# A change to a kernel

A Trainium2 kernel in raw Bass. Each change is traced through the code before it is run; then its result is given, and at the end why.

## The inputs

From the reference program:

~~~python
kernel_name = 'mk_perceiver_d1_seqx_r2_06c047'
~~~

The reference program's inputs, by name, type and shape:

~~~text
x: float32 [2, 128, 512]
ctx_1024: float32 [2, 2048, 512]
L0_xattn_Wq: float32 [512, 512]
L0_xattn_bq: float32 [512]
L0_xattn_Wk: float32 [512, 512]
L0_xattn_bk: float32 [512]
L0_xattn_Wv: float32 [512, 512]
L0_xattn_bv: float32 [512]
L0_xattn_Wo: float32 [512, 512]
L0_xattn_bo: float32 [512]
L0_attn_wq: float32 [512, 512]
L0_attn_bq: float32 [512]
L0_attn_wk: float32 [512, 512]
L0_attn_bk: float32 [512]
L0_attn_wv: float32 [512, 512]
L0_attn_bv: float32 [512]
L0_attn_wo: float32 [512, 512]
L0_attn_bo: float32 [512]
L0_attn_gamma: float32 [512]
L0_attn_beta: float32 [512]
L0_ffn_W_router: float32 [512, 4]
L0_ffn_W1: float32 [4, 512, 2048]
L0_ffn_b1: float32 [4, 2048]
L0_ffn_Wo: float32 [2048, 512]
L0_ffn_bo: float32 [512]
L0_ffn_ln_gamma: float32 [512]
L0_ffn_ln_beta: float32 [512]
~~~

## The kernel

This version passes the check below. Parts that the changes do not touch are left out, as marked.

~~~python
from contextlib import ExitStack
import concourse.bass as bass
from concourse import mybir
F32 = mybir.dt.float32
F32R = mybir.dt.float32r
ALU = mybir.AluOpType
ACT = mybir.ActivationFunctionType
AX = mybir.AxisListType
P = 128
KB = 1024
EPS = 1e-5
EPS_FFN = 1e-12
def perceiver_block(nc, a, out):
    B, T, D = a["x"].shape
    S = a["ctxT"].shape[0] // B * a["ctxT"].shape[3]
    H = 16
    DH = D // H
    KT = D // P
    HPG = P // DH
    G = H // HPG
    CH = a["ctxT"].shape[3]
    C = S // CH
    JT = CH // P
    NKT = S // P
    TOK = B * T
    E = a["W_router"].shape[2]
    I = a["W1"].shape[2]
    IT = I // P
    IC = I // CH
    NW1 = E * KT
    SCALE = float(DH) ** -0.5
    NH2 = B * H
    TPH = T // H
    G2 = NH2 // HPG
    assert G == JT and T == P and TPH * H == P and KT == G and IC * B == 8
    with ExitStack() as ctx:
        base = -(-nc.sbuf_base // 32) * 32
        ctx.enter_context(nc.sbuf_tensor("arena", [P, (207 * KB) // 4], F32))
        def at(name, shape, dtype, kb):
            return nc.alloc_sbuf_tensor_at(name, shape, dtype, offset=base + int(kb * KB))
        def sem(name):
            return ctx.enter_context(nc.semaphore(name))
# ... lines 43 to 48 left out
        ctxH = [at(f"ctxH{c}", [P, KT, CH], F32R, 32 + 8 * c) for c in range(C)]
        ctxL = [at(f"ctxL{c}", [P, KT, CH], F32R, 64 + 8 * c) for c in range(C)]
        raw = [at(f"raw{c}", [P, KT, CH], F32, 64 + 8 * c) for c in range(C)]
        V = at("V", [P, NKT, D], F32, 96)
        Pm = at("Pm", [P, HPG, S], F32, 128)
        PT = at("PT", [P, 2, HPG, JT, T], F32, 160)
        Kr = at("Kr", [P, C, CH], F32, 176)
        x = at("x_sb", [P, B, D], F32, 192)
        qT = at("qT", [P, G, TOK], F32, 196)
        attnT = at("attnT", [P, G, TOK], F32, 200)
        ident = at("ident", [P, P], F32, 204)
        RT = at("RT", [P, T], F32, 204.5)
        rexp = at("rexp", [P, HPG, DH], F32, 205)
# ... lines 62 to 86 left out
        KM = at("KM", [P, G2, HPG, P], F32, 136)
# ... lines 88 to 104 left out
        def cols(n):
            col[0] += n
            assert col[0] <= 384
            return small[:, col[0] - n:col[0]]
        NLN = 5 * B
# ... lines 110 to 115 left out
        bias3 = cols(3 * G).rearrange("p (k g) -> p k g", k=3)
        mx = cols(2 * HPG * C).rearrange("p (k h c) -> p k h c", k=2, h=HPG)
        den = cols(B * H).rearrange("p (n h) -> p n h", h=HPG)
        recip = cols(HPG)
# ... lines 120 to 127 left out
        ps = ctx.enter_context(nc.psum_tensor("ps", [P, 8, CH], F32))
        T_BANKS = (4, 5)
        K_BANK, PV_BANK = 6, 7
        QKV_BANKS = (4, 5, 6, 7, 0, 1)
        QK2_BANKS = (2, 0)
        CT_BANKS = (2, 0)
        NP = B * G
        NOT_YET = 3.0e38
        x_in, wq_in, wk_in, wv_in, bias_in = (sem(n) for n in ("x_in", "wq_in", "wk_in", "wv_in", "bias_in"))
        raw_in = [sem(f"raw_in{c}") for c in range(C)]
# ... lines 138 to 144 left out
        ctx_hi, ctx_split, ctx_hi1, ctx_split1 = sem("ctx_hi"), sem("ctx_split"), sem("ctx_hi1"), sem("ctx_split1")
        k_mm, k_done = sem("k_mm"), sem("k_done")
        v_mm, v_act, v_dve = sem("v_mm"), sem("v_act"), sem("v_dve")
        s_mm, s_done = sem("s_mm"), sem("s_done")
        exp_done, t_mm = sem("exp_done"), sem("t_mm")
        pt_act, pt_dve = sem("pt_act"), sem("pt_dve")
        pv_mm, rexp_done, r_mm, r_copied, o_done = (
            sem(n) for n in ("pv_mm", "rexp_done", "r_mm", "r_copied", "o_done"))
        dve_step = sem("dve_step")
# ... lines 154 to 166 left out
        qkv_dram = nc.dram_tensor("qkv_dram", [B, 3, T, D], F32, kind="Internal").ap()
        c_dram = nc.dram_tensor("c_dram", [B, T, D], F32, kind="Internal").ap()
# ... lines 169 to 173 left out
        def _(sp):
            sp.dma_start(wk_raw[:], a["xWk"]).then_inc(wk_in, 16)
            sp.dma_start(raw[0][:], a["ctxT"][0]).then_inc(raw_in[0], 16)
            sp.dma_start(bias3, a["bias3"]).then_inc(bias_in, 16)
            sp.dma_start(wv_raw[:], a["xWv"]).then_inc(wv_in, 16)
            sp.dma_start(x[:], a["x"].rearrange("b t d -> t b d")).then_inc(x_in, 16)
            sp.dma_start(wq[:], a["xWq"]).then_inc(wq_in, 16)
            for c in range(1, C):
                sp.dma_start(raw[c][:], a["ctxT"][c]).then_inc(raw_in[c], 16)
            for c in range(C):
                sp.wait_ge(k_mm, C * (G - 1) + c + 1)
                sp.dma_start(raw[c][:], a["ctxT"][C + c]).then_inc(raw_in[c], 16)
            sp.wait_ge(v_mm, B * C * JT)
            sp.dma_start(wo[:], a["xWo"]).then_inc(wo_in, 16)
            sp.dma_start(wq2[:], a["wq"]).then_inc(wqkv2_in, 16)
            sp.wait_ge(k_mm, NP * C)
            sp.dma_start(wk2[:], a["wk"]).then_inc(wqkv2_in, 16)
            sp.dma_start(wv2[:], a["wv"]).then_inc(wqkv2_in, 16)
            sp.dma_start(wo2[:], a["wo"]).then_inc(wo2_in, 16)
            w1_v = a["W1"].rearrange("e (k p) i -> (e k) p i", p=P)
            for n in range(2):
                sp.dma_start(w1raw[n][:], w1_v[n]).then_inc(w1_in[n], 16)
            sp.wait_ge(s_mm, NP * C * HPG)
            for n in range(2):
                sp.dma_start(rowsA[:, n, :], a["rows"][n:n + 1, :].to_broadcast([P, D])).then_inc(rowsA_in, 16)
            sp.dma_start(wr[:], a["W_router"]).then_inc(wr_in, 16)
            sp.wait_ge(pv_mm, NP * C)
            for n in range(8):
                sp.dma_start(rows[:, n, :], a["rows"][2 + n:3 + n, :].to_broadcast([P, D])).then_inc(rows_in, 16)
            for b in range(B):
                sp.wait_ge(qkv_ready, 3 * (b + 1))
                sp.dma_start(qkv_by_token[b], qkvn[:, b, :, :]).then_inc(qkv_out[b], 16)
                sp.wait_ge(qkv_out[b], 16)
                sp.dma_start(qkvp[:, b, :, :, :], qkv_by_position[b]).then_inc(qkv_in[b], 16)
            sp.dma_start(b1raw[:], a["b1"]).then_inc(b1_in, 16)
            for b in range(B):
                sp.wait_ge(c2_ready, b + 1)
                sp.dma_start(c_by_position[b], c2[b][:]).then_inc(c2_out[b], 16)
                sp.wait_ge(c2_out[b], 16)
                sp.dma_start(cn[:, b, :], c_dram[b]).then_inc(c2_in[b], 16)
            for n in range(2, NW1):
                sp.wait_ge(w1_split, n - 1)
                sp.dma_start(w1raw[n % 2][:], w1_v[n]).then_inc(w1_in[n % 2], 16)
                if n == 3:
                    sp.wait_ge(o2_mm, B)
                    sp.wait_ge(b1_split, 2)
                    sp.dma_start(woF[:], a["ffn_Wo"]).then_inc(woF_in, 16)
            for b in range(B):
                sp.wait_ge(out_ready, b + 1)
                sp.dma_start(out[b], u[:, b, :]).then_inc(stored, 16)
            sp.wait_ge(stored, 16 * B)
        @block.gpsimd
        def _(pool):
            pool.memset(ident[:], 0.0).then_inc(ident_done, 1)
            pool.memset(minus_half, -0.5).then_inc(half_done, 1)
            for e in range(E):
                pool.memset(order[:, e:e + 1], float(E - e)).then_inc(half_done, 1)
            pool.wait_ge(ident_done, 1)
            pool.affine_select(out=ident[:], in_=ident[:], compare_op=ALU.not_equal, fill=1.0, base=0,
                               pattern=[[-1, P]], channel_multiplier=1).then_inc(ident_done, 1)
            def rsqrt(n):
                pool.wait_ge(half_done, 1 + E)
                pool.wait_ge(var_done, n + 1)
                pool.tensor_tensor(rstd[:, n:n + 1], vareps[:, n:n + 1], minus_half, ALU.pow).then_inc(rstd_done, 1)
            for b in range(B):
                rsqrt(b)
            pool.wait_ge(v_mm, C * JT)
            for c in range(C):
                pool.wait_ge(raw_in[c], 32)
                pool.tensor_copy(ctxH[c][:], raw[c][:]).then_inc(ctx_hi1, 1)
                pool.wait_ge(ctx_hi1, c + 1)
                pool.tensor_tensor(ctxL[c][:], raw[c][:], ctxH[c][:].bitcast(F32), ALU.subtract).then_inc(ctx_split1, 1)
            pool.wait_ge(pv_mm, NP * C)
            pool.memset(KM[:], 0.0).then_inc(km_zero, 1)
            pool.wait_ge(km_zero, 1)
            for n in range(B, NLN):
                rsqrt(n)
        @block.scalar
        def _(act):
            act.wait_ge(wv_in, 16)
            act.copy(wvH[:], wv_raw[:]).then_inc(wv_hi, 1)
            def values(b, c, j):
                n = (b * C + c) * JT + j
                act.wait_ge(v_mm, n + 1)
                if b:
                    act.wait_ge(pv_mm, G * C)
                act.copy(V[:, c * JT + j, :], ps[:, T_BANKS[j % 2], :]).then_inc(v_act, 1)
            def exponentials(p, i):
                act.wait_ge(s_done, (p * C + C - 1) * HPG + i + 1)
                act.activation(Pm[:, i, :], Pm[:, i, :], ACT.Exp, bias=mx[:, p % 2, i, C - 1:C], scale=-1.0,
                               accum_out=den[:, p, i:i + 1]).then_inc(exp_done, 1)
            def probs_T(p, c, i):
                act.wait_ge(t_mm, (p * C + c) * HPG + i + 1)
                if p * C + c >= 2:
                    act.wait_ge(pv_mm, p * C + c - 1)
                act.copy(PT[:, c % 2, i, :, :].rearrange("p k t -> p (k t)"),
                         ps[:, T_BANKS[i % 2], :]).then_inc(pt_act, 1)
            def reciprocals_T(p):
                act.wait_ge(r_mm, p + 1)
                if p:
                    act.wait_ge(o_done, 2 * p)
                act.copy(RT[:], ps[:, PV_BANK, P:2 * P]).then_inc(r_copied, 1)
# ... lines 276 to 282 left out
            for m in range(G):
                act.wait_ge(q_mm, m + 1)
                act.activation(qT[:, m, :], ps[:, (m + 2) % 4, 0:TOK], ACT.Identity, bias=bqs[:, m:m + 1],
                               scale=SCALE).then_inc(q_done, 1)
            for c in range(1, C):
                for j in (0, 2):
                    values(0, c, j)
            for p in range(1, NP + 1):
                late = p >= 2 and p != G + 1
                if p == G + 1:
                    n = [(c, j) for c in range(C) for j in (0, 2)]
                    for i in range(HPG):
                        exponentials(p - 1, i)
                        values(1, *n[i])
                    for c, j in n[HPG:]:
                        values(1, c, j)
                else:
                    exponentials(p - 1, 0)
                    exponentials(p - 1, 1)
                    if late:
                        reciprocals_T(p - 2)
                    exponentials(p - 1, 2)
                probs_T(p - 1, 0, 0)
                probs_T(p - 1, 0, 1)
                if p != G + 1:
                    exponentials(p - 1, 3)
                probs_T(p - 1, 0, 2)
                for c in range(1, C):
                    for i in range(3):
                        probs_T(p - 1, c, i)
                if p == G:
                    reciprocals_T(p - 1)
            reciprocals_T(NP - 1)
            def transposed(dst, sem_in, b, bank, sem_out):
                act.wait_ge(sem_in, b + 1)
                act.copy(dst[:, :, b * T:(b + 1) * T],
                         ps[:, bank, :].rearrange("p (k t) -> p k t", k=KT)).then_inc(sem_out, 1)
# ... lines 320 to 357 left out
        def _(dve):
            steps = [0]
            def step(ins):
                steps[0] += 1
                ins.then_inc(dve_step, 1)
                dve.wait_ge(dve_step, steps[0])
# ... lines 364 to 371 left out
            def split(c):
                dve.wait_ge(raw_in[c], 16)
                dve.tensor_copy(ctxH[c][:], raw[c][:]).then_inc(ctx_hi, 1)
                dve.wait_ge(ctx_hi, c + 1)
                dve.tensor_tensor(ctxL[c][:], raw[c][:], ctxH[c][:].bitcast(F32), ALU.subtract).then_inc(ctx_split, 1)
            def keys(p, c):
                n = p * C + c
                dve.wait_ge(k_mm, n + 1)
                if p:
                    dve.wait_ge(s_mm, (n - C + 1) * HPG)
                dve.tensor_scalar(Kr[:, c, :], ps[:, K_BANK, :], bias3[:, 1, p % G:p % G + 1], None,
                                  ALU.add).then_inc(k_done, 1)
            def values(b, c, j):
                n = (b * C + c) * JT + j
                dve.wait_ge(v_mm, n + 1)
                if b:
                    dve.wait_ge(pv_mm, G * C)
                dve.tensor_copy(V[:, c * JT + j, :], ps[:, T_BANKS[j % 2], :]).then_inc(v_dve, 1)
            def negative_scores(p, c):
                for i in range(HPG):
                    n = (p * C + c) * HPG + i
                    dve.wait_ge(s_mm, n + 1)
                    if p:
                        dve.wait_ge(t_mm, n - C * HPG + 1)
                    if c:
                        dve.wait_ge(s_done, n - HPG + 1)
                    dve.tensor_scalar(Pm[:, i, c * CH:(c + 1) * CH], ps[:, i, :], -1.0,
                                      mx[:, p % 2, i, c - 1:c] if c else NOT_YET, ALU.mult, ALU.min,
                                      accum_out=mx[:, p % 2, i, c:c + 1]).then_inc(s_done, 1)
            def probs_T(p, c):
                dve.wait_ge(t_mm, (p * C + c) * HPG + HPG)
                if p * C + c >= 2:
                    dve.wait_ge(pv_mm, p * C + c - 1)
                dve.tensor_copy(PT[:, c % 2, HPG - 1, :, :].rearrange("p k t -> p (k t)"),
                                ps[:, T_BANKS[1], :]).then_inc(pt_dve, 1)
            def reciprocals(p):
                dve.wait_ge(exp_done, HPG * (p + 1))
                dve.reciprocal(recip, den[:, p, :]).then_inc(rexp_done, 1)
                dve.wait_ge(rexp_done, 2 * p + 1)
                if p:
                    dve.wait_ge(r_mm, p)
                dve.tensor_copy(rexp[:], recip.rearrange("p (h o) -> p h o", o=1).to_broadcast([P, HPG, DH]))\
                   .then_inc(rexp_done, 1)
            def outputs(p):
                b, g = divmod(p, G)
                dst = attnT[:, g, b * T:(b + 1) * T]
                dve.wait_ge(r_copied, p + 1)
                dve.wait_ge(pv_mm, C * (p + 1))
                dve.tensor_tensor(dst, ps[:, PV_BANK, 0:T], RT[:], ALU.mult).then_inc(o_done, 1)
                dve.wait_ge(o_done, 2 * p + 1)
                dve.tensor_scalar(dst, dst, bias3[:, 2, g:g + 1], None, ALU.add).then_inc(o_done, 1)
            dve.wait_ge(wk_in, 16)
            step(dve.tensor_copy(wkH[:], wk_raw[:]))
            dve.tensor_tensor(wkL[:], wk_raw[:], wkH[:].bitcast(F32), ALU.subtract).then_inc(wk_split, 1)
            split(0)
            dve.wait_ge(wv_hi, 1)
            dve.tensor_tensor(wvL[:], wv_raw[:], wvH[:].bitcast(F32), ALU.subtract).then_inc(wv_split, 1)
            dve.wait_ge(bias_in, 16)
            keys(0, 0)
            dve.tensor_scalar(bqs, bias3[:, 0, :], SCALE, None, ALU.mult).then_inc(bq_scaled, 1)
            dve.wait_ge(x_in, 16)
            for b in range(B):
                statistics(x[:, b, :], EPS, b)
# ... lines 435 to 439 left out
            negative_scores(0, 0)
            for c in range(1, C):
                keys(0, c)
                if c + 1 < C:
                    split(c + 1)
                for j in (1, 3):
                    values(0, c, j)
                negative_scores(0, c)
            for p in range(1, NP + 1):
                late = p >= 2 and p != G + 1
                if late:
                    reciprocals(p - 2)
                if p < NP:
                    keys(p, 0)
                    keys(p, 1)
                if late:
                    outputs(p - 2)
                if p < NP:
                    keys(p, 2)
                for c in range(C):
                    probs_T(p - 1, c)
                    if p < NP:
                        negative_scores(p, c)
                        if c == 1:
                            keys(p, 3)
                if p == G:
                    reciprocals(p - 1)
                    outputs(p - 1)
                    for c in range(C):
                        for j in (1, 3):
                            values(1, c, j)
            reciprocals(NP - 1)
# ... lines 472 to 475 left out
            for b in range(B):
# ... lines 477 to 599 left out
        def _(pe):
# ... lines 601 to 604 left out
            def product(dst, pairs):
                for n, (l, r) in enumerate(pairs):
                    mm = pe.matmul(dst, l, r, start=(n == 0), stop=(n == len(pairs) - 1))
                return mm
            def keys(p, c):
                b, g = divmod(p, G)
                if b:
                    pe.wait_ge(ctx_split1, c + 1)
                else:
                    pe.wait_ge(ctx_split, c + 1)
                if p * C + c:
                    pe.wait_ge(k_done, p * C + c)
                f = slice(g * P, (g + 1) * P)
                product(ps[:, K_BANK, :], [(w[:, k, f], t[:, k, :]) for k in range(KT)
                                           for w, t in ((wkH, ctxH[c]), (wkL, ctxH[c]), (wkH, ctxL[c]))]).then_inc(k_mm, 1)
            def values(b, c, j):
                n = (b * C + c) * JT + j
                if j % 2 == 0 and n > 1:
                    pe.wait_ge(v_act, n // 2)
                if j % 2 and n > 1:
                    pe.wait_ge(v_dve, n // 2)
                if b and c == 0 and j < 2:
                    pe.wait_ge(pt_act, 3 * C * G)
                    pe.wait_ge(pt_dve, C * G)
                t = slice(j * P, (j + 1) * P)
                product(ps[:, T_BANKS[j % 2], :], [(l[:, k, t], w[:, k, :]) for k in range(KT)
                                                   for l, w in ((ctxH[c], wvH), (ctxH[c], wvL), (ctxL[c], wvH))])\
                    .then_inc(v_mm, 1)
            def scores(p, c):
                n = p * C + c
                b, g = divmod(p, G)
                pe.wait_ge(k_done, n + 1)
                for i in range(HPG):
                    q = slice(DH * i, DH * (i + 1))
                    if n:
                        pe.wait_ge(s_done, (n - 1) * HPG + i + 1)
                    pe.matmul(ps[:, i, :], qT[q, g, b * T:(b + 1) * T], Kr[q, c, :], start=True, stop=True)\
                        .then_inc(s_mm, 1)
            def probs_T(p, c, i):
                pe.wait_ge(exp_done, HPG * p + i + 1)
                n = p * C + c
                if i == 0 and n:
                    pe.wait_ge(pt_act, 3 * n)
                if i == 1 and n:
                    pe.wait_ge(pt_dve, n)
                if i >= 2:
                    pe.wait_ge(pt_act, 3 * n + i - 1)
                for j in range(JT):
                    last = pe.transpose(ps[:, T_BANKS[i % 2], j * P:(j + 1) * P],
                                        Pm[:, i, c * CH + j * P:c * CH + (j + 1) * P], ident[:])
                last.then_inc(t_mm, 1)
            def weighted_values(p, c):
                n = p * C + c
                pe.wait_ge(pt_act, 3 * (n + 1))
                pe.wait_ge(pt_dve, n + 1)
                if c == 0 and p:
                    pe.wait_ge(o_done, 2 * p)
                g = p % G
                for j in range(JT):
                    for i in range(HPG):
                        q = slice(DH * i, DH * (i + 1))
                        last = pe.matmul(ps[q, PV_BANK, 0:T], V[:, c * JT + j, (HPG * g + i) * DH:(HPG * g + i + 1) * DH],
                                         PT[:, c % 2, i, j, :], start=(c == 0 and j == 0),
                                         stop=(c == C - 1 and j == JT - 1))
                last.then_inc(pv_mm, 1)
            def reciprocals_T(p):
                pe.wait_ge(rexp_done, 2 * (p + 1))
                pe.matmul(ps[:, PV_BANK, P:2 * P], rexp[:].rearrange("p h d -> p (h d)"), ident[:],
                          start=True, stop=True).then_inc(r_mm, 1)
            pe.wait_ge(wk_split, 1)
            keys(0, 0)
# ... lines 676 to 688 left out
            scores(0, 0)
            for c in range(1, C):
                keys(0, c)
                for j in range(JT):
                    values(0, c, j)
                scores(0, c)
            for p in range(1, NP + 1):
                more = p < NP
                late = p >= 2 and p != G + 1
                if more:
                    keys(p, 0)
                if late:
                    weighted_values(p - 2, C - 1)
                    reciprocals_T(p - 2)
                if more:
                    keys(p, 1)
                if p == 1 or p == G + 1:
                    pe.wait_ge(v_act, p // G * 2 * C + 2 * C)
                    pe.wait_ge(v_dve, p // G * 2 * C + 2 * C)
                for c in range(C):
                    probs_T(p - 1, c, 0)
                    probs_T(p - 1, c, 1)
                    if c == 0 and more:
                        keys(p, 2)
                    if c:
                        weighted_values(p - 1, c - 1)
                    probs_T(p - 1, c, 2)
                    probs_T(p - 1, c, 3)
                    if more:
                        scores(p, c)
                        if c == 1:
                            keys(p, 3)
                if p == G:
                    weighted_values(p - 1, C - 1)
                    reciprocals_T(p - 1)
                    for c in range(C):
                        for j in range(JT):
                            values(1, c, j)
            weighted_values(NP - 1, C - 1)
            reciprocals_T(NP - 1)
            pe.wait_ge(wo_in, 16)
            pe.wait_ge(o_done, 2 * NP)
            pe.wait_ge(s_done, NP * C * HPG)
# ... lines 732 to 851 left out
ROWS = ("L0_xattn_bo", "L0_attn_bq", "L0_attn_bk", "L0_attn_bv", "L0_attn_bo", "L0_attn_beta", "L0_attn_gamma",
        "L0_ffn_bo", "L0_ffn_ln_beta", "L0_ffn_ln_gamma")
def kernel(**inputs):
# ... lines 855 to 858 left out
    B, T, D = v["x"].shape
    CH = 512
# ... lines 861 to 876 left out
    for name, t in laid.items():
        t = np.ascontiguousarray(t)
        arrays["in_" + name] = t
        aps[name] = nc.dram_tensor("in_" + name, t.shape, mybir.dt.from_np(t.dtype), kind="ExternalInput").ap()
    out = nc.dram_tensor("out_dram", (B, T, D), F32, kind="ExternalOutput").ap()
# ... lines 882 to 885 left out
~~~

## The check

Each version is built for the chip and then run in the instruction-level simulator with its race detector on. The run must end, and the outputs must be finite and agree with the reference within bounds. A version can fail by a data race, a semaphore race, a deadlock, NaN or inf, wrong values, a read of memory that it has not written, or a refusal by the build. The simulator fills memory that was never written with NaN and refuses most reads of bytes that still belong to an earlier tile.

## Change 1, to the kernel above

~~~diff
--- before.py
+++ after.py
@@ -50,15 +50,19 @@
         ctxL = [at(f"ctxL{c}", [P, KT, CH], F32R, 64 + 8 * c) for c in range(C)]
         raw = [at(f"raw{c}", [P, KT, CH], F32, 64 + 8 * c) for c in range(C)]
         V = at("V", [P, NKT, D], F32, 96)
-        Pm = at("Pm", [P, HPG, S], F32, 128)
-        PT = at("PT", [P, 2, HPG, JT, T], F32, 160)
-        Kr = at("Kr", [P, C, CH], F32, 176)
+        NS = 7
+        Sm = [at(f"Sm{n}", [P, HPG, JT, T], F32, 128 + 8 * n) for n in range(NS)]
+        Kr = at("Kr", [P, 2, CH], F32, 184)
+        run = at("run", [P, HPG, T], F32, 188)
+        mb = at("mb", [P, HPG, T], F32, 190)
+        acc = at("acc", [P, HPG, T], F32, 192)
+        tmp = at("tmp", [P, HPG, T], F32, 194)
         x = at("x_sb", [P, B, D], F32, 192)
         qT = at("qT", [P, G, TOK], F32, 196)
         attnT = at("attnT", [P, G, TOK], F32, 200)
         ident = at("ident", [P, P], F32, 204)
         RT = at("RT", [P, T], F32, 204.5)
-        rexp = at("rexp", [P, HPG, DH], F32, 205)
+        ones = at("ones", [P, DH], F32, 205)
         small = at("small", [P, 384], F32, 205.5)
         wq = at("wq", [P, KT, D], F32, 160)
         xn = at("xn", [P, B, D], F32, 168)
@@ -114,9 +118,7 @@
         minus_half = cols(1)
         bqs = cols(G)
         bias3 = cols(3 * G).rearrange("p (k g) -> p k g", k=3)
-        mx = cols(2 * HPG * C).rearrange("p (k h c) -> p k h c", k=2, h=HPG)
-        den = cols(B * H).rearrange("p (n h) -> p n h", h=HPG)
-        recip = cols(HPG)
+        mq = cols(HPG)
         mx2 = cols(NH2)
         recip2 = cols(NH2)
         logit = cols(B * E).rearrange("p (b e) -> p b e", b=B)
@@ -132,7 +134,19 @@
         QK2_BANKS = (2, 0)
         CT_BANKS = (2, 0)
         NP = B * G
-        NOT_YET = 3.0e38
+        NCH = NP * C
+        LAG = 6
+        M_BANK, DEN_BANK = T_BANKS
+        V1_SLOT = (G - 1) * C + LAG + 1
+        POOLED = (0, 1, 3, 4, 5, 6)
+        def pooled(n):
+            return n // C in POOLED and n % C < C - 1
+        def denominator(p):
+            return ps[:, PV_BANK, P:2 * P] if p in POOLED else ps[:, DEN_BANK, 0:T]
+        def sums_through(n):
+            return sum(pooled(k) for k in range(n + 1))
+        def sums_before(p):
+            return sum(q < p for q in POOLED)
         x_in, wq_in, wk_in, wv_in, bias_in = (sem(n) for n in ("x_in", "wq_in", "wk_in", "wv_in", "bias_in"))
         raw_in = [sem(f"raw_in{c}") for c in range(C)]
         wo_in, wqkv2_in, wo2_in, rowsA_in, rows_in, w1_in0, w1_in1, woF_in, wr_in, b1_in = (
@@ -146,11 +160,11 @@
         k_mm, k_done = sem("k_mm"), sem("k_done")
         v_mm, v_act, v_dve = sem("v_mm"), sem("v_act"), sem("v_dve")
         s_mm, s_done = sem("s_mm"), sem("s_done")
-        exp_done, t_mm = sem("exp_done"), sem("t_mm")
-        pt_act, pt_dve = sem("pt_act"), sem("pt_dve")
-        pv_mm, rexp_done, r_mm, r_copied, o_done = (
-            sem(n) for n in ("pv_mm", "rexp_done", "r_mm", "r_copied", "o_done"))
-        dve_step = sem("dve_step")
+        run_step, run_ready, mT_mm, m_ready, mB_mm, mb_done = (
+            sem(n) for n in ("run_step", "run_ready", "mT_mm", "m_ready", "mB_mm", "mb_done"))
+        sub_done, exp_done, add_step, summed = (sem(n) for n in ("sub_done", "exp_done", "add_step", "summed"))
+        pv_mm, den_mm, o_step, o_done = (sem(n) for n in ("pv_mm", "den_mm", "o_step", "o_done"))
+        dve_step, ones_set = sem("dve_step"), sem("ones_set")
         wo_mm, yT_mm, yT_done, qkv_mm, qkv_ready = (sem(n) for n in ("wo_mm", "yT_mm", "yT_done", "qkv_mm", "qkv_ready"))
         c2_ready, ones_ready, v2_ready, q2T_mm, k2T_mm = (sem(n) for n in ("c2_ready", "ones_ready", "v2_ready", "q2T_mm", "k2T_mm"))
         qt2_ready, km_zero, km_ready, s2_mm, sub2_done = (sem(n) for n in ("qt2_ready", "km_zero", "km_ready", "s2_mm", "sub2_done"))
@@ -193,11 +207,14 @@
             w1_v = a["W1"].rearrange("e (k p) i -> (e k) p i", p=P)
             for n in range(2):
                 sp.dma_start(w1raw[n][:], w1_v[n]).then_inc(w1_in[n], 16)
-            sp.wait_ge(s_mm, NP * C * HPG)
+            sp.wait_ge(s_mm, NCH * HPG)
             for n in range(2):
                 sp.dma_start(rowsA[:, n, :], a["rows"][n:n + 1, :].to_broadcast([P, D])).then_inc(rowsA_in, 16)
+            sp.wait_ge(mT_mm, NP)
+            sp.wait_ge(den_mm, len(POOLED))
+            sp.dma_start(x[:], a["x"].rearrange("b t d -> t b d")).then_inc(x_in, 16)
+            sp.wait_ge(pv_mm, NCH)
             sp.dma_start(wr[:], a["W_router"]).then_inc(wr_in, 16)
-            sp.wait_ge(pv_mm, NP * C)
             for n in range(8):
                 sp.dma_start(rows[:, n, :], a["rows"][2 + n:3 + n, :].to_broadcast([P, D])).then_inc(rows_in, 16)
             for b in range(B):
@@ -225,6 +242,7 @@
         @block.gpsimd
         def _(pool):
             pool.memset(ident[:], 0.0).then_inc(ident_done, 1)
+            pool.memset(ones[:], 1.0).then_inc(ones_set, 1)
             pool.memset(minus_half, -0.5).then_inc(half_done, 1)
             for e in range(E):
                 pool.memset(order[:, e:e + 1], float(E - e)).then_inc(half_done, 1)
@@ -237,13 +255,41 @@
                 pool.tensor_tensor(rstd[:, n:n + 1], vareps[:, n:n + 1], minus_half, ALU.pow).then_inc(rstd_done, 1)
             for b in range(B):
                 rsqrt(b)
-            pool.wait_ge(v_mm, C * JT)
-            for c in range(C):
-                pool.wait_ge(raw_in[c], 32)
-                pool.tensor_copy(ctxH[c][:], raw[c][:]).then_inc(ctx_hi1, 1)
-                pool.wait_ge(ctx_hi1, c + 1)
-                pool.tensor_tensor(ctxL[c][:], raw[c][:], ctxH[c][:].bitcast(F32), ALU.subtract).then_inc(ctx_split1, 1)
-            pool.wait_ge(pv_mm, NP * C)
+            steps = [0]
+            def denominators(n):
+                t = Sm[n % NS]
+                before = sums_through(n) - 1
+                pool.wait_ge(exp_done, n + 1)
+                if before:
+                    pool.wait_ge(summed, before)
+                if n % C == 0:
+                    if sums_before(n // C):
+                        pool.wait_ge(den_mm, sums_before(n // C))
+                    pool.tensor_tensor(acc[:], t[:, :, 0, :], t[:, :, 1, :], ALU.add).then_inc(add_step, 1)
+                    steps[0] += 1
+                else:
+                    for j in range(2):
+                        pool.tensor_tensor(acc[:], acc[:], t[:, :, j, :], ALU.add).then_inc(add_step, 1)
+                        steps[0] += 1
+                        if j == 0:
+                            pool.wait_ge(add_step, steps[0])
+                pool.wait_ge(add_step, steps[0])
+                pool.tensor_tensor(acc[:], acc[:], t[:, :, 2, :], ALU.add).then_inc(add_step, 1)
+                steps[0] += 1
+                pool.wait_ge(add_step, steps[0])
+                pool.tensor_tensor(acc[:], acc[:], t[:, :, 3, :], ALU.add).then_inc(summed, 1)
+            for n in range(NCH):
+                if n == 2 * C:
+                    pool.wait_ge(v_mm, C * JT)
+                    for c in range(C):
+                        pool.wait_ge(raw_in[c], 32)
+                        pool.tensor_copy(ctxH[c][:], raw[c][:]).then_inc(ctx_hi1, 1)
+                        pool.wait_ge(ctx_hi1, c + 1)
+                        pool.tensor_tensor(ctxL[c][:], raw[c][:], ctxH[c][:].bitcast(F32),
+                                           ALU.subtract).then_inc(ctx_split1, 1)
+                if pooled(n):
+                    denominators(n)
+            pool.wait_ge(pv_mm, NCH)
             pool.memset(KM[:], 0.0).then_inc(km_zero, 1)
             pool.wait_ge(km_zero, 1)
             for n in range(B, NLN):
@@ -252,27 +298,38 @@
         def _(act):
             act.wait_ge(wv_in, 16)
             act.copy(wvH[:], wv_raw[:]).then_inc(wv_hi, 1)
+            def keys(n):
+                g = n // C % G
+                act.wait_ge(k_mm, n + 1)
+                if n >= 2:
+                    act.wait_ge(s_mm, (n - 1) * HPG)
+                act.activation(Kr[:, n % 2, :], ps[:, K_BANK, :], ACT.Identity, bias=bias3[:, 1, g:g + 1],
+                               scale=1.0).then_inc(k_done, 1)
             def values(b, c, j):
                 n = (b * C + c) * JT + j
                 act.wait_ge(v_mm, n + 1)
                 if b:
-                    act.wait_ge(pv_mm, G * C)
+                    act.wait_ge(pv_mm, C * (G - 1) + c + 1)
                 act.copy(V[:, c * JT + j, :], ps[:, T_BANKS[j % 2], :]).then_inc(v_act, 1)
-            def exponentials(p, i):
-                act.wait_ge(s_done, (p * C + C - 1) * HPG + i + 1)
-                act.activation(Pm[:, i, :], Pm[:, i, :], ACT.Exp, bias=mx[:, p % 2, i, C - 1:C], scale=-1.0,
-                               accum_out=den[:, p, i:i + 1]).then_inc(exp_done, 1)
-            def probs_T(p, c, i):
-                act.wait_ge(t_mm, (p * C + c) * HPG + i + 1)
-                if p * C + c >= 2:
-                    act.wait_ge(pv_mm, p * C + c - 1)
-                act.copy(PT[:, c % 2, i, :, :].rearrange("p k t -> p (k t)"),
-                         ps[:, T_BANKS[i % 2], :]).then_inc(pt_act, 1)
-            def reciprocals_T(p):
-                act.wait_ge(r_mm, p + 1)
+            def scores(n):
+                if n >= NS:
+                    act.wait_ge(pv_mm, n - NS + 1)
+                    if pooled(n - NS):
+                        act.wait_ge(summed, sums_through(n - NS))
+                for i in range(HPG):
+                    act.wait_ge(s_mm, n * HPG + i + 1)
+                    act.copy(Sm[n % NS][:, i, :, :].rearrange("p j t -> p (j t)"), ps[:, i, :]).then_inc(s_done, 1)
+            def maxima(p):
+                act.wait_ge(mB_mm, p + 1)
                 if p:
-                    act.wait_ge(o_done, 2 * p)
-                act.copy(RT[:], ps[:, PV_BANK, P:2 * P]).then_inc(r_copied, 1)
+                    act.wait_ge(sub_done, C * p)
+                act.copy(mb[:].rearrange("p h t -> p (h t)"), ps[:, M_BANK, :]).then_inc(mb_done, 1)
+            def exponentials(n):
+                act.wait_ge(sub_done, n + 1)
+                t = Sm[n % NS][:].rearrange("p h j t -> p (h j t)")
+                act.activation(t, t, ACT.Exp).then_inc(exp_done, 1)
+            act.wait_ge(bias_in, 16)
+            keys(0)
             for j in (0, 2):
                 values(0, 0, j)
             for b in range(B):
@@ -284,35 +341,21 @@
                 act.wait_ge(q_mm, m + 1)
                 act.activation(qT[:, m, :], ps[:, (m + 2) % 4, 0:TOK], ACT.Identity, bias=bqs[:, m:m + 1],
                                scale=SCALE).then_inc(q_done, 1)
-            for c in range(1, C):
-                for j in (0, 2):
-                    values(0, c, j)
-            for p in range(1, NP + 1):
-                late = p >= 2 and p != G + 1
-                if p == G + 1:
-                    n = [(c, j) for c in range(C) for j in (0, 2)]
-                    for i in range(HPG):
-                        exponentials(p - 1, i)
-                        values(1, *n[i])
-                    for c, j in n[HPG:]:
-                        values(1, c, j)
-                else:
-                    exponentials(p - 1, 0)
-                    exponentials(p - 1, 1)
-                    if late:
-                        reciprocals_T(p - 2)
-                    exponentials(p - 1, 2)
-                probs_T(p - 1, 0, 0)
-                probs_T(p - 1, 0, 1)
-                if p != G + 1:
-                    exponentials(p - 1, 3)
-                probs_T(p - 1, 0, 2)
-                for c in range(1, C):
-                    for i in range(3):
-                        probs_T(p - 1, c, i)
-                if p == G:
-                    reciprocals_T(p - 1)
-            reciprocals_T(NP - 1)
+            for n in range(NCH + LAG):
+                if n >= LAG:
+                    exponentials(n - LAG)
+                if n < NCH:
+                    scores(n)
+                if n > C and n % C == 1:
+                    maxima(n // C - 1)
+                if n + 1 < NCH:
+                    keys(n + 1)
+                if n + 1 < C:
+                    for j in (0, 2):
+                        values(0, n + 1, j)
+                if 0 <= n - V1_SLOT < C:
+                    for j in (0, 2):
+                        values(1, n - V1_SLOT, j)
             def transposed(dst, sem_in, b, bank, sem_out):
                 act.wait_ge(sem_in, b + 1)
                 act.copy(dst[:, :, b * T:(b + 1) * T],
@@ -374,51 +417,46 @@
                 dve.tensor_copy(ctxH[c][:], raw[c][:]).then_inc(ctx_hi, 1)
                 dve.wait_ge(ctx_hi, c + 1)
                 dve.tensor_tensor(ctxL[c][:], raw[c][:], ctxH[c][:].bitcast(F32), ALU.subtract).then_inc(ctx_split, 1)
-            def keys(p, c):
-                n = p * C + c
-                dve.wait_ge(k_mm, n + 1)
-                if p:
-                    dve.wait_ge(s_mm, (n - C + 1) * HPG)
-                dve.tensor_scalar(Kr[:, c, :], ps[:, K_BANK, :], bias3[:, 1, p % G:p % G + 1], None,
-                                  ALU.add).then_inc(k_done, 1)
             def values(b, c, j):
                 n = (b * C + c) * JT + j
                 dve.wait_ge(v_mm, n + 1)
                 if b:
-                    dve.wait_ge(pv_mm, G * C)
+                    dve.wait_ge(pv_mm, C * (G - 1) + c + 1)
                 dve.tensor_copy(V[:, c * JT + j, :], ps[:, T_BANKS[j % 2], :]).then_inc(v_dve, 1)
-            def negative_scores(p, c):
-                for i in range(HPG):
-                    n = (p * C + c) * HPG + i
-                    dve.wait_ge(s_mm, n + 1)
-                    if p:
-                        dve.wait_ge(t_mm, n - C * HPG + 1)
-                    if c:
-                        dve.wait_ge(s_done, n - HPG + 1)
-                    dve.tensor_scalar(Pm[:, i, c * CH:(c + 1) * CH], ps[:, i, :], -1.0,
-                                      mx[:, p % 2, i, c - 1:c] if c else NOT_YET, ALU.mult, ALU.min,
-                                      accum_out=mx[:, p % 2, i, c:c + 1]).then_inc(s_done, 1)
-            def probs_T(p, c):
-                dve.wait_ge(t_mm, (p * C + c) * HPG + HPG)
-                if p * C + c >= 2:
-                    dve.wait_ge(pv_mm, p * C + c - 1)
-                dve.tensor_copy(PT[:, c % 2, HPG - 1, :, :].rearrange("p k t -> p (k t)"),
-                                ps[:, T_BANKS[1], :]).then_inc(pt_dve, 1)
-            def reciprocals(p):
-                dve.wait_ge(exp_done, HPG * (p + 1))
-                dve.reciprocal(recip, den[:, p, :]).then_inc(rexp_done, 1)
-                dve.wait_ge(rexp_done, 2 * p + 1)
-                if p:
-                    dve.wait_ge(r_mm, p)
-                dve.tensor_copy(rexp[:], recip.rearrange("p (h o) -> p h o", o=1).to_broadcast([P, HPG, DH]))\
-                   .then_inc(rexp_done, 1)
+            run_steps = [0]
+            def running_max(n):
+                t = Sm[n % NS]
+                dve.wait_ge(s_done, HPG * (n + 1))
+                dst = tmp if n % C else run
+                if n:
+                    dve.wait_ge(run_ready, n)
+                red = dve.tensor_reduce(dst[:], t[:].rearrange("p h j t -> p h t j"), AX.X, ALU.max)
+                if n % C == 0:
+                    red.then_inc(run_ready, 1)
+                    return
+                run_steps[0] += 1
+                red.then_inc(run_step, 1)
+                dve.wait_ge(run_step, run_steps[0])
+                dve.tensor_tensor(run[:], run[:], tmp[:], ALU.max).then_inc(run_ready, 1)
+            def maxima(p):
+                dve.wait_ge(mT_mm, p + 1)
+                dve.tensor_reduce(mq, ps[:, M_BANK, :].rearrange("p (h t) -> p h t", h=HPG), AX.X, ALU.max)\
+                   .then_inc(m_ready, 1)
+            def subtract(n):
+                t = Sm[n % NS]
+                dve.wait_ge(mb_done, n // C + 1)
+                dve.tensor_tensor(t[:], t[:], mb[:].rearrange("p h (o t) -> p h o t", o=1).to_broadcast([P, HPG, JT, T]),
+                                  ALU.subtract).then_inc(sub_done, 1)
             def outputs(p):
                 b, g = divmod(p, G)
                 dst = attnT[:, g, b * T:(b + 1) * T]
-                dve.wait_ge(r_copied, p + 1)
                 dve.wait_ge(pv_mm, C * (p + 1))
-                dve.tensor_tensor(dst, ps[:, PV_BANK, 0:T], RT[:], ALU.mult).then_inc(o_done, 1)
-                dve.wait_ge(o_done, 2 * p + 1)
+                if p in POOLED:
+                    dve.wait_ge(den_mm, sums_before(p) + 1)
+                dve.reciprocal(RT[:], denominator(p)).then_inc(o_step, 1)
+                dve.wait_ge(o_step, 2 * p + 1)
+                dve.tensor_tensor(dst, ps[:, PV_BANK, 0:T], RT[:], ALU.mult).then_inc(o_step, 1)
+                dve.wait_ge(o_step, 2 * p + 2)
                 dve.tensor_scalar(dst, dst, bias3[:, 2, g:g + 1], None, ALU.add).then_inc(o_done, 1)
             dve.wait_ge(wk_in, 16)
             step(dve.tensor_copy(wkH[:], wk_raw[:]))
@@ -427,7 +465,6 @@
             dve.wait_ge(wv_hi, 1)
             dve.tensor_tensor(wvL[:], wv_raw[:], wvH[:].bitcast(F32), ALU.subtract).then_inc(wv_split, 1)
             dve.wait_ge(bias_in, 16)
-            keys(0, 0)
             dve.tensor_scalar(bqs, bias3[:, 0, :], SCALE, None, ALU.mult).then_inc(bq_scaled, 1)
             dve.wait_ge(x_in, 16)
             for b in range(B):
@@ -437,42 +474,28 @@
             for b in range(B):
                 normalize(x[:, b, :], xn[:, b, :], b)
             split(1)
-            negative_scores(0, 0)
-            for c in range(1, C):
-                keys(0, c)
-                if c + 1 < C:
-                    split(c + 1)
-                for j in (1, 3):
-                    values(0, c, j)
-                negative_scores(0, c)
-            for p in range(1, NP + 1):
-                late = p >= 2 and p != G + 1
-                if late:
-                    reciprocals(p - 2)
-                if p < NP:
-                    keys(p, 0)
-                    keys(p, 1)
-                if late:
-                    outputs(p - 2)
-                if p < NP:
-                    keys(p, 2)
-                for c in range(C):
-                    probs_T(p - 1, c)
-                    if p < NP:
-                        negative_scores(p, c)
-                        if c == 1:
-                            keys(p, 3)
-                if p == G:
-                    reciprocals(p - 1)
-                    outputs(p - 1)
-                    for c in range(C):
-                        for j in (1, 3):
-                            values(1, c, j)
-            reciprocals(NP - 1)
+            for n in range(NCH + LAG):
+                if n + 1 < C:
+                    if n + 2 < C:
+                        split(n + 2)
+                    for j in (1, 3):
+                        values(0, n + 1, j)
+                if 0 <= n - 1 < NCH:
+                    running_max(n - 1)
+                if n >= C and n % C == 0 and n <= NCH:
+                    maxima(n // C - 1)
+                if n - LAG >= C and (n - LAG) % C == 0:
+                    outputs((n - LAG) // C - 1)
+                if 0 <= n - (LAG - 1) < NCH:
+                    subtract(n - (LAG - 1))
+                if 0 <= n - V1_SLOT < C:
+                    for j in (1, 3):
+                        values(1, n - V1_SLOT, j)
             outputs(NP - 1)
             names = ("bk", "bv", "bo", "beta", "gamma", "fbo", "fbeta", "fgamma")
             row = {n: rows[:, k, :] for k, n in enumerate(names)} | {"xbo": rowsA[:, 0, :], "bq": rowsA[:, 1, :]}
             dve.wait_ge(rowsA_in, 32)
+            dve.wait_ge(x_in, 32)
             for b in range(B):
                 step(dve.tensor_tensor(x[:, b, :], x[:, b, :], row["xbo"], ALU.add))
             for b in range(B):
@@ -606,14 +629,15 @@
                 for n, (l, r) in enumerate(pairs):
                     mm = pe.matmul(dst, l, r, start=(n == 0), stop=(n == len(pairs) - 1))
                 return mm
-            def keys(p, c):
+            def keys(n):
+                p, c = divmod(n, C)
                 b, g = divmod(p, G)
                 if b:
                     pe.wait_ge(ctx_split1, c + 1)
                 else:
                     pe.wait_ge(ctx_split, c + 1)
-                if p * C + c:
-                    pe.wait_ge(k_done, p * C + c)
+                if n:
+                    pe.wait_ge(k_done, n)
                 f = slice(g * P, (g + 1) * P)
                 product(ps[:, K_BANK, :], [(w[:, k, f], t[:, k, :]) for k in range(KT)
                                            for w, t in ((wkH, ctxH[c]), (wkL, ctxH[c]), (wkH, ctxL[c]))]).then_inc(k_mm, 1)
@@ -623,56 +647,72 @@
                     pe.wait_ge(v_act, n // 2)
                 if j % 2 and n > 1:
                     pe.wait_ge(v_dve, n // 2)
-                if b and c == 0 and j < 2:
-                    pe.wait_ge(pt_act, 3 * C * G)
-                    pe.wait_ge(pt_dve, C * G)
+                if b and j == 0:
+                    pe.wait_ge(mb_done, (V1_SLOT + c - 1) // C)
                 t = slice(j * P, (j + 1) * P)
                 product(ps[:, T_BANKS[j % 2], :], [(l[:, k, t], w[:, k, :]) for k in range(KT)
                                                    for l, w in ((ctxH[c], wvH), (ctxH[c], wvL), (ctxL[c], wvH))])\
                     .then_inc(v_mm, 1)
-            def scores(p, c):
-                n = p * C + c
-                b, g = divmod(p, G)
+            def scores(n):
+                b, g = divmod(n // C, G)
                 pe.wait_ge(k_done, n + 1)
+                for j in range(JT):
+                    for i in range(HPG):
+                        q = slice(DH * i, DH * (i + 1))
+                        if n and j == 0:
+                            pe.wait_ge(s_done, (n - 1) * HPG + i + 1)
+                        mm = pe.matmul(ps[:, i, j * P:(j + 1) * P], Kr[q, n % 2, j * P:(j + 1) * P],
+                                       qT[q, g, b * T:(b + 1) * T], start=True, stop=True)
+                        if j == JT - 1:
+                            mm.then_inc(s_mm, 1)
+            def values_made(slot):
+                return 2 * C + 2 * max(0, min(C, slot - V1_SLOT))
+            def maxima_T(p, slot):
+                pe.wait_ge(run_ready, C * (p + 1))
+                pe.wait_ge(v_act, values_made(slot + 1))
+                if p:
+                    pe.wait_ge(mb_done, p)
                 for i in range(HPG):
-                    q = slice(DH * i, DH * (i + 1))
-                    if n:
-                        pe.wait_ge(s_done, (n - 1) * HPG + i + 1)
-                    pe.matmul(ps[:, i, :], qT[q, g, b * T:(b + 1) * T], Kr[q, c, :], start=True, stop=True)\
-                        .then_inc(s_mm, 1)
-            def probs_T(p, c, i):
-                pe.wait_ge(exp_done, HPG * p + i + 1)
-                n = p * C + c
-                if i == 0 and n:
-                    pe.wait_ge(pt_act, 3 * n)
-                if i == 1 and n:
-                    pe.wait_ge(pt_dve, n)
-                if i >= 2:
-                    pe.wait_ge(pt_act, 3 * n + i - 1)
-                for j in range(JT):
-                    last = pe.transpose(ps[:, T_BANKS[i % 2], j * P:(j + 1) * P],
-                                        Pm[:, i, c * CH + j * P:c * CH + (j + 1) * P], ident[:])
-                last.then_inc(t_mm, 1)
-            def weighted_values(p, c):
-                n = p * C + c
-                pe.wait_ge(pt_act, 3 * (n + 1))
-                pe.wait_ge(pt_dve, n + 1)
+                    last = pe.transpose(ps[:, M_BANK, i * P:(i + 1) * P], run[:, i, :], ident[:])
+                last.then_inc(mT_mm, 1)
+            def maxima_rows(p, slot):
+                pe.wait_ge(m_ready, p + 1)
+                pe.wait_ge(v_act, values_made(slot))
+                for i in range(HPG):
+                    last = pe.matmul(ps[:, M_BANK, i * P:(i + 1) * P], mq[:, i:i + 1].to_broadcast([P, P]), ident[:],
+                                     start=True, stop=True)
+                last.then_inc(mB_mm, 1)
+            def weighted_values(n):
+                p, c = divmod(n, C)
+                pe.wait_ge(exp_done, n + 1)
+                if p % G == 0:
+                    pe.wait_ge(v_act, 2 * (C * (p // G) + c + 1))
+                    pe.wait_ge(v_dve, 2 * (C * (p // G) + c + 1))
                 if c == 0 and p:
-                    pe.wait_ge(o_done, 2 * p)
+                    pe.wait_ge(o_done, p)
                 g = p % G
+                t = Sm[n % NS]
                 for j in range(JT):
                     for i in range(HPG):
                         q = slice(DH * i, DH * (i + 1))
                         last = pe.matmul(ps[q, PV_BANK, 0:T], V[:, c * JT + j, (HPG * g + i) * DH:(HPG * g + i + 1) * DH],
-                                         PT[:, c % 2, i, j, :], start=(c == 0 and j == 0),
-                                         stop=(c == C - 1 and j == JT - 1))
+                                         t[:, i, j, :], start=(c == 0 and j == 0), stop=(c == C - 1 and j == JT - 1))
+                if p not in POOLED:
+                    for j in range(JT):
+                        for i in range(HPG):
+                            last = pe.matmul(denominator(p)[DH * i:DH * (i + 1)], ones[:], t[:, i, j, :],
+                                             start=(c == 0 and j == 0), stop=(c == C - 1 and j == JT - 1))
                 last.then_inc(pv_mm, 1)
-            def reciprocals_T(p):
-                pe.wait_ge(rexp_done, 2 * (p + 1))
-                pe.matmul(ps[:, PV_BANK, P:2 * P], rexp[:].rearrange("p h d -> p (h d)"), ident[:],
-                          start=True, stop=True).then_inc(r_mm, 1)
+                if c == C - 1 and p in POOLED:
+                    pe.wait_ge(summed, sums_through(n))
+                    for i in range(HPG):
+                        den = denominator(p)[DH * i:DH * (i + 1)]
+                        for j in range(JT):
+                            pe.matmul(den, ones[:], t[:, i, j, :], start=(j == 0), stop=False)
+                        last = pe.matmul(den, ones[:], acc[:, i, :], start=False, stop=True)
+                    last.then_inc(den_mm, 1)
             pe.wait_ge(wk_split, 1)
-            keys(0, 0)
+            keys(0)
             pe.wait_ge(wv_split, 1)
             for j in range(JT):
                 values(0, 0, j)
@@ -686,49 +726,27 @@
                 product(ps[:, (m + 2) % 4, 0:TOK], [(wq[:, k, m * P:(m + 1) * P], xnT[:, k, :]) for k in range(KT)])\
                     .then_inc(q_mm, 1)
             pe.wait_ge(q_done, G)
-            scores(0, 0)
-            for c in range(1, C):
-                keys(0, c)
-                for j in range(JT):
-                    values(0, c, j)
-                scores(0, c)
-            for p in range(1, NP + 1):
-                more = p < NP
-                late = p >= 2 and p != G + 1
-                if more:
-                    keys(p, 0)
-                if late:
-                    weighted_values(p - 2, C - 1)
-                    reciprocals_T(p - 2)
-                if more:
-                    keys(p, 1)
-                if p == 1 or p == G + 1:
-                    pe.wait_ge(v_act, p // G * 2 * C + 2 * C)
-                    pe.wait_ge(v_dve, p // G * 2 * C + 2 * C)
-                for c in range(C):
-                    probs_T(p - 1, c, 0)
-                    probs_T(p - 1, c, 1)
-                    if c == 0 and more:
-                        keys(p, 2)
-                    if c:
-                        weighted_values(p - 1, c - 1)
-                    probs_T(p - 1, c, 2)
-                    probs_T(p - 1, c, 3)
-                    if more:
-                        scores(p, c)
-                        if c == 1:
-                            keys(p, 3)
-                if p == G:
-                    weighted_values(p - 1, C - 1)
-                    reciprocals_T(p - 1)
-                    for c in range(C):
-                        for j in range(JT):
-                            values(1, c, j)
-            weighted_values(NP - 1, C - 1)
-            reciprocals_T(NP - 1)
+            pe.wait_ge(ones_set, 1)
+            for n in range(NCH + LAG):
+                if n < NCH:
+                    scores(n)
+                if n > C and n % C == 1:
+                    maxima_rows(n // C - 1, n)
+                if n + 1 < NCH:
+                    keys(n + 1)
+                if n + 1 < C:
+                    for j in range(JT):
+                        values(0, n + 1, j)
+                if 0 <= n - V1_SLOT < C:
+                    for j in range(JT):
+                        values(1, n - V1_SLOT, j)
+                if n >= C and n % C == 0 and n <= NCH:
+                    maxima_T(n // C - 1, n)
+                if n >= LAG:
+                    weighted_values(n - LAG)
             pe.wait_ge(wo_in, 16)
-            pe.wait_ge(o_done, 2 * NP)
-            pe.wait_ge(s_done, NP * C * HPG)
+            pe.wait_ge(o_done, NP)
+            pe.wait_ge(s_done, NCH * HPG)
             for b in range(B):
                 product(ps[:, b, :], [(attnT[:, k, b * T:(b + 1) * T], wo[:, k, :]) for k in range(KT)])\
                     .then_inc(wo_mm, 1)
~~~

### Trace

1. The diff, in order.
- Layout: `Pm`, `PT`, `rexp` go. `Sm0..6` take 128-184 KB, `Kr` (2 chunks) 184, `run` 188, `mb` 190, `acc` 192, `tmp` 194, `ones` 205. `acc` and `tmp` overlie `x`.
- Small columns: `mx`, `den`, `recip` go, `mq` comes. Constants: `LAG`, `V1_SLOT`, `POOLED`, `M_BANK`=4, `DEN_BANK`=5. Semaphores are renamed.
- sp: `x` is reloaded, and `wr` moves behind `pv_mm`.
- pool: `ones` memset and `denominators`; the batch-1 split sits at n=8.
- act: `keys`, `scores`, `maxima`, `exponentials`, in a slot loop.
- dve: `running_max`, `maxima`, `subtract`, `outputs`, in a slot loop, plus a second `x_in` wait.
- pe: transposed `scores`, `maxima_T`, `maxima_rows`, `weighted_values` with denominators, in a slot loop.

2. Sizes. `V` [P,NKT,D] fills 96-128 and `ctxH` steps 8 KB from 32 to 64, so C=4. `x` fills 4 KB, so B=2. With CH=512: G=4, HPG=4, JT=4, NP=8, NCH=32, LAG=6, V1_SLOT=3*4+6+1=19.

3. Are the new overlaps safe? `Sm4` at 160 lies on `wq`. Act writes it in `scores(4)`, after PE's `pe.wait_ge(q_done, G)`, which follows every read of `wq`. `acc` is first written after `exp_done` 1, long after `normalize` read `x`. The reload waits `mT_mm` 8 (so `run_ready` 32, the last use of `tmp`) and `den_mm` 6 (the last use of `acc`). Dve adds `x_in` 32. These close. The addresses of `rowsA`, `wr`, `xnT` and `wk_raw` are in left-out lines, so overlaps with them stay undecided.

4. Is the `Sm` ring sound? `scores(7)` rewrites Sm0 after `pv_mm` 1 and `summed` 1. `scores(20)` waits `pv_mm` 14; PE does `weighted_values(13)` at slot 19. `scores(31)` waits `pv_mm` 25, produced at slot 30. `running_max` of the old tile precedes its subtract, exponential and PV product. The ring holds.

5. Scores and keys in PSUM. PE writes bank i after `s_done` (n-1)*4+i+1 and increments `s_mm` only at j=3. Each row tile i has its own bank, so no two of them access one bank at the same time, which the Trainium skill's PSUM page says different row tiles cannot do. `Kr[:, n % 2]` is rewritten after `s_mm` (n-1)*4, meaning the scores of n-2 are complete. Bank 6 is rewritten after `k_done` n.

6. Maximum path. Transposing `run` and reducing over X leaves `mq[t, h]`; the product of broadcast `mq` with `ident` gives the maximum along t in every partition. For p=0: PE `maxima_T` is at slot 4, dve `maxima` at 4, PE `maxima_rows` at 5, act `maxima` at 5, `subtract(0)` at 5, and `exponentials(0)` at 6. `run` is rewritten by `running_max(4)` at slot 5, after dve has waited `mT_mm` 1. `mb` is rewritten after `sub_done` 4p. This path has a producer for each wait in the first trips.

7. Denominators. For pooled p the group in bank 7, columns 128-255, starts with `start=(j == 0)`, clearing has_written bits in quadrant i. The PV group of those quadrants has already had its last matmul, so nothing more accumulates there. Chunks 0-2 come through `acc` and chunk 3 through PE, so each is counted once. For p=2, bank 5 is written at slots 14-17 and read by `outputs(2)` at dve slot 18; PE waits `o_done` 3 in `weighted_values(12)` at slot 18, before `values(1, 0, 1)` reuses bank 5 at slot 19. No conflict there.

8. Pool's split at n=8 waits `raw_in` 32, fed after `k_mm` 13..16, reached by PE slot 15. Pool's denominators through chunk 6 are already done, so PE and act up to slot 15 need nothing later from pool: `scores(14)` waits only `summed` 6, and `weighted_values(9)` belongs to the unpooled p=2. This wait ends.

9. Batch-1 values, slot 19. PE: `values(1, 0, j)` for j=0..3, n=16..19. For odd j, `pe.wait_ge(v_dve, n // 2)` asks 8, then 9. Batch 0 left `v_dve` at 8. Dve at slot 19 does `running_max(18)`, `subtract(14)`, then `values(1, 0, 1)` and `(1, 0, 3)`, taking `v_dve` to 10. Here 19 % 4 = 3, so no `maxima` stands in front. Its `pv_mm` 13 is produced at PE slot 18. The slot completes.

10. Slot 20 on PE, where 20 % 4 == 0. The order is `scores(20)`, `keys(21)`, `values(1, 1, 0..3)`, then `maxima_T(4, 20)`. The values have n=20..23. For j=1, n=21 needs `v_dve` 10, which is available. For j=3, n=23 needs `v_dve` 23 // 2 = 11. The eleventh increment is dve's copy `values(1, 1, 1)`.

11. Slot 20 on dve. The order is `running_max(19)`, then `maxima(4)` because `n >= C and n % C == 0`, then `subtract(15)`, then `values(1, 1, 1)`. (`outputs` needs (20-6) % 4 == 0, which is false.) `maxima(4)` opens with `dve.wait_ge(mT_mm, 5)`.
Who makes `mT_mm` 5? `maxima_T` increments once each at slots 4, 8, 12, 16 and 20, so only the slot-20 call gives the fifth. On PE it stands after `values(1, 1, 3)`.

12. Can another route break this? `v_dve` is incremented only in dve's `values`; its first ten are used by slot 19. `mT_mm` is incremented only in `maxima_T`. Waits sit in each engine's instruction stream, so neither passes its own wait. PE waits for `v_dve` 11 and dve waits for `mT_mm` 5: a closed cycle on every schedule. Act is not in it: it stalls on its own after `v_act` 11, waiting for `v_mm` that PE never issues.

13. Remaining places. In batch 0 the values occupy slots 0-2, before the first `maxima` at slot 4, so the same pairing never occurs there. Act's `maxima(4)` at slot 21 faces PE's `maxima_rows(4)`, placed ahead of `values(1, 2, ...)`, so that order would be consistent.

14. Weighing. The ring, PSUM banks and denominators printed here are ordered up to slot 20. The hidden addresses are only an open question, and the late `rowsA` load (behind `s_mm` 128) is never reached. The cycle of steps 10-12 is certain, with values in the queue ahead of `maxima_T` on PE but behind `maxima` on dve. The forecast is a hang at slot 20.

Verdict before the run: it deadlocks (chance of passing: 3 in 100).

### Result

The version deadlocked.

~~~text
DeadlockException: Deadlock detected!
simulate(): machine quiescent with 32 timeline(s) still parked — deadlock:
  core 0 I-1269: parked on SemWait { wait: SyncWait { sync_type: semaphore, id: 145, ant_name: Some("mT_mm"), wait_mode: sem_ge_imm, wait_value: Some(5), wait_reg: None }, receive_overhead_ns: 7 }
  core 0 I-153: parked on SemWait { wait: SyncWait { sync_type: semaphore, id: 138, ant_name: Some("v_mm"), wait_mode: sem_ge_imm, wait_value: Some(32), wait_reg: None }, receive_overhead_ns: 0 }
  core 0 I-3217: parked on SemWait { wait: SyncWait { sync_type: semaphore, id: 140, ant_name: Some("v_dve"), wait_mode: sem_ge_imm, wait_value: Some(11), wait_reg: None }, receive_overhead_ns: 29 }
[cut]
~~~

## Trying a fix

Steps 10 to 12 found this: dve stands at `mT_mm` 5 in `maxima(4)`, PE at `v_dve` 11 in `values(1, 1, 3)`; sp's `v_mm` 32 follows, and the rest is cut. Dve's copies must precede `maxima`; advancing `maxima_T` ahead of the slot's values, with its `v_act` wait lowered to suit, would put bank 4's values over unread maxima.

~~~diff
--- before.py
+++ after.py
@@ -483,6 +483,4 @@
                 if 0 <= n - 1 < NCH:
                     running_max(n - 1)
-                if n >= C and n % C == 0 and n <= NCH:
-                    maxima(n // C - 1)
                 if n - LAG >= C and (n - LAG) % C == 0:
                     outputs((n - LAG) // C - 1)
@@ -492,4 +490,6 @@
                     for j in (1, 3):
                         values(1, n - V1_SLOT, j)
+                if n >= C and n % C == 0 and n <= NCH:
+                    maxima(n // C - 1)
             outputs(NP - 1)
             names = ("bk", "bv", "bo", "beta", "gamma", "fbo", "fbeta", "fgamma")
~~~

At slot 20 dve now takes `v_dve` to 12 before it waits for `mT_mm` 5, so PE reaches `maxima_T(4, 20)`. `subtract(15)` needs only `mb_done` 4, and `m_ready` 5 still precedes slot 21. The next rewrite of `run` still follows the `mT_mm` wait. Slots 21 to 37 count through. The remaining risk is an overlap in left-out addresses, chiefly `rowsA`, loaded after `s_mm` 128 while late tiles are live. Chance of passing: 84 in 100.

The patched version deadlocked.

~~~text
DeadlockException: Deadlock detected!
simulate(): machine quiescent with 9 timeline(s) still parked — deadlock:
  Core 0: PE is stuck at I-4192 (EventSemaphore, just before kernel.py:682): m_ready (Sem146) is 8 and must be >= 9. Everything found on this core that adds to it has run; DVE I-1394 (TensorReduce, kernel.py:443) is the last in program order.
  Core 0: PL is stuck at I-421 (Memset, kernel.py:293): pv_mm (Sem153) is 31 and must be >= 32. PE I-4229 (Matmult, kernel.py:703) would add 1, but comes 36 instructions after I-4192, where PE is stuck.
  Core 0: DVE is stuck at I-1411 (Reciprocal, kernel.py:456): pv_mm (Sem153) is 31 and must be >= 32. PE I-4229 (Matmult, kernel.py:703) would add 1, but comes 36 instructions after I-4192, where PE is stuck.
[cut]
~~~

### A second try, on top of the first

The first fault is gone: PE has passed slot 20, and `m_ready` stands at 8. The patch fell short of a second slip that the hang hid. The slot loops run to n = NCH+LAG-1 = 37. There `n > C and n % C == 1` holds, so the change's PE line calls `maxima_rows(8, 37)`, which waits for `m_ready` 9. Dve's `maxima` is bounded by `n <= NCH` and makes eight, for the eight pairs. `weighted_values(31)` stands behind that wait, so `pv_mm` stays at 31; pool's memset and dve's `outputs(7)` wait for 32. Act has the same unbounded line: `maxima(8)` would wait for `mB_mm` 9; whether its report is in the cut part is not shown. Both calls need the bound `n <= NCH + 1`, which keeps slot 33 and drops slot 37. A ninth `m_ready` would only serve a pair that does not exist.

~~~diff
--- before.py
+++ after.py
@@ -347,5 +347,5 @@
                 if n < NCH:
                     scores(n)
-                if n > C and n % C == 1:
+                if n > C and n % C == 1 and n <= NCH + 1:
                     maxima(n // C - 1)
                 if n + 1 < NCH:
@@ -731,5 +731,5 @@
                 if n < NCH:
                     scores(n)
-                if n > C and n % C == 1:
+                if n > C and n % C == 1 and n <= NCH + 1:
                     maxima_rows(n // C - 1, n)
                 if n + 1 < NCH:
~~~

Both calls now run at slots 5, 9, up to 33, eight times each, matching eight `m_ready` and eight `mB_mm`. PE then reaches `weighted_values(31)` at slot 37, `pv_mm` becomes 32, and `outputs(7)` brings `o_done` to 8. The other conditional calls are bounded by `NCH`, `C` or the pair count. Left are the code behind the loops, not reached so far, and the undecided addresses, chiefly of `rowsA`; no race was reported up to this point. Chance of passing: 88 in 100.

The patched version passed the check.

The run confirms the new order at slot 20 and the bound `n <= NCH + 1` on act and PE together; neither `n <= NCH + 1` was run alone, and nothing was run on a chip. The patch cures both deadlocks and undoes none of the change. In every slot with dve's `maxima` after slot 4, which has no `subtract`, its read of the transposes now follows `subtract`. Two sentences of the first try are false. "Dve's copies must precede `maxima`": `maxima_T` could move instead, if it asked for fewer `v_act` and the values waited for `m_ready`. "Slots 21 to 37 count through": slot 37 did not. The worry over `rowsA` was a guess at left-out lines.

## Why change 1 failed

The first rule: in-order streams may wait for each other, but no stream may stand at a wait whose increment another issues only after a wait that the first can meet only later in its own order. It follows from steps 10 to 12. Before the change both engines kept the batch-1 values in one block at `p == G`, in the same order among their other stages, and no maxima stage shared bank 4 with them.

The second rule: a periodic call whose condition holds again in the loop after its last item needs the bound of its producer, plus its own delay. The old loops took the pairs by `p`, and PE's guarded the last round with `more`.

A chip would hang too: by the code neither wait of the first cycle can be met, and the Trainium skill's page on debugging hangs names unsatisfiable semaphore waits as a cause.

The trace in hindsight. Steps 10 to 12 decided it. Step 8 is false in "`scores(14)` waits only `summed` 6": `pooled(7)` is false, so `scores(14)` waits `pv_mm` 8, and `summed` 6 belongs to `scores(13)`. It is also false in "PE and act up to slot 15 need nothing later from pool": `keys(16)`, in PE's slot 15, waits `ctx_split1` 1, which that split makes. The split still ends, since `k_mm` 16 comes from `keys(15)` in slot 14. Step 12 is false in "stalls on its own after `v_act` 11": PE issues j=2 once `v_act` is 11, giving `v_mm` 23. Act copies it, reaches `v_act` 12, and parks in `exponentials(15)` on `sub_done` 16, behind VectorE's `maxima(4)`. None of these alters the cycle. Step 3 left overlaps open on left-out addresses; the patched version ran to its end with no race reported, so none of them failed the check. The last slots went untraced, and the second hang stood there.

To carry over. When per-engine loops are rewritten as one slot schedule, list each engine's call order in the slots where two periodic stages coincide, and check that no engine's wait needs an increment which another engine issues only after a wait that the first engine can meet only later in its own order, directly or through further engines. Then count each stage's calls through the last slot, and compare the counts of the two sides of every semaphore.
